# A change to a kernel

A Trainium2 kernel in raw Bass. Each change is traced through the code before it is run; then its result is given, and at the end why.

## The inputs

The reference program's inputs, by name, type and shape:

~~~text
L0_attn_x: float32 [1, 2048, 256]
L0_attn_W_qkv: float32 [256, 768]
L0_attn_W_o: float32 [256, 256]
L0_ffn_w_gate_up: float32 [2048, 256]
L0_ffn_w_proj: float32 [256, 1024]
L1_attn_Wq: float32 [256, 256]
L1_attn_bq: float32 [256]
L1_attn_Wk: float32 [256, 256]
L1_attn_bk: float32 [256]
L1_attn_Wv: float32 [256, 256]
L1_attn_bv: float32 [256]
L1_attn_Wo: float32 [256, 256]
L1_attn_bo: float32 [256]
L1_ffn_w_gate: float32 [256, 1024]
L1_ffn_w_up: float32 [256, 1024]
L1_ffn_w_down: float32 [1024, 256]
~~~

## The kernel

This version passes the check below. Parts that the changes do not touch are left out, as marked.

~~~python
from collections import namedtuple
from contextlib import ExitStack
import numpy as np
import concourse.bass as bass
from concourse import mybir
F32 = mybir.dt.float32
F32R = mybir.dt.float32r
BF16 = mybir.dt.bfloat16
ALU = mybir.AluOpType
ACT = mybir.ActivationFunctionType
AX = mybir.AxisListType
P = 128
TOK = 2048
D = 256
NT = TOK // P
BLK = 512
NB = TOK // BLK
TPB = BLK // P
KD = D // P
HEADS = 16
HD = D // HEADS
HID = 4 * D
NCH = HID // P
GCH = 4
GROUP = 64
HG = 4
NG = HEADS // HG
VW = 32
SROWS = 6 * HD
# ... lines 30 to 32 left out
RMS_EPS = float(np.finfo(np.float32).eps)
NEG = -3.0e38
def ds(a, n):
    return bass.ds(a, n)
# ... lines 37 to 47 left out
def blocks_of(eng, body):
    body(0)
    with eng.Fori(1, NB - 1) as b:
        body(b)
    body(NB - 1)
def is_first(b):
    return isinstance(b, int) and b == 0
def is_last(b):
    return isinstance(b, int) and b == NB - 1
LN_SEMS = "stat aggr var rstd xn tr xhi xlo"
def dve_layernorm(e, g, s, b):
    for j in range(TPB):
        ins = e.bn_stats(g.stats[:, j, :], g.x[:, ds(b * TPB + j, 1), :].rearrange("p a d -> p (a d)"))
    ins.then_inc(s.stat, 1)
    e.wait_ge(s.stat, b + 1)
    e.tensor_copy(g.fence[:, 0:1], g.stats[:, 0, 0:1])
    for j in range(TPB):
        ins = e.bn_aggr(g.mv[:, j, :], g.stats[:, j, :])
    ins.then_inc(s.aggr, 1)
# ... lines 67 to 71 left out
    for j in range(TPB):
        ins = e.tensor_scalar(g.xn[:, j, :], g.x[:, ds(b * TPB + j, 1), :].rearrange("p a d -> p (a d)"),
                              g.mv[:, j, 0:1], g.rstd[:, j:j + 1], ALU.subtract, ALU.mult)
    ins.then_inc(s.xn, 1)
# ... lines 76 to 78 left out
def pe_transpose(e, g, s, b, src):
    for k in range(KD):
        for j in range(TPB):
            ins = e.transpose(g.ps[:, k, j * P:(j + 1) * P], src(j, k), g.ident[:, :])
    ins.then_inc(s.tr, 1)
def act_hi(e, g, s, b):
    e.wait_ge(s.tr, b + 1)
    for k in range(KD):
        e.activation(g.xh[:, k, :], g.ps[:, k, :], ACT.Copy).then_inc(s.xhi, 1)
def dve_lo(e, g, s, b):
    for k in range(KD):
        e.wait_ge(s.xhi, b * KD + k + 1)
        e.tensor_tensor(g.xl[:, k, :], g.ps[:, k, :], g.xh[:, k, :].bitcast(F32), ALU.subtract).then_inc(s.xlo, 1)
def setup_phase(nc, g, a):
    NW = KD * 2 * HID + NCH * D
    C = 512
    with ExitStack() as ctx:
        s = named(g, nc, "set", "cst xin w wb ab sums sc pos neg wh df done misc")
        raw = ctx.enter_context(nc.sbuf_tensor("set_raw", [P, NW], F32))
        wb = ctx.enter_context(nc.sbuf_tensor("set_wb", [P, NW], BF16))
        ab = ctx.enter_context(nc.sbuf_tensor("set_abs", [P, NW], BF16))
# ... lines 100 to 129 left out
        def _(e):
            e.wait_ge(s.cst, 17)
            for c in range(n):
# ... lines 133 to 135 left out
                e.matmul(g.ps[:, c % 4, :], ones[:, :], ab[:, c * C:(c + 1) * C],
                         start=True, stop=True).then_inc(s.sums, 1)
        @block.vector
        def _(e):
            e.wait_ge(s.cst, 16)
            e.tensor_copy(g.identb[:, :], g.ident[:, :])
            e.tensor_copy(g.later[:, :], g.cst[:, 2 * P + BLK:3 * P + BLK])
            e.tensor_copy(ones[:, :], g.cst[:, P + BLK:2 * P + BLK]).then_inc(s.cst, 1)
            for c in range(n):
# ... lines 145 to 147 left out
                e.tensor_scalar(sc[:, cs], g.ps[:, c % 4, :], 1.0 / GROUP, 1e-8, ALU.mult, ALU.max).then_inc(s.sc, 1)
# ... lines 149 to 161 left out
                e.tensor_tensor(g.wt[:, cs], wb[:, cs], pos[:, h, :], ALU.add).then_inc(s.done, 1)
            e.wait_ge(s.done, n)
def split_phase(nc, g, name, loads, small=()):
    with ExitStack() as ctx:
        s = named(g, nc, name, "w hi lo sm")
        widths = [int(np.prod(dims)) for _, dims, _, _ in loads]
        raw = ctx.enter_context(nc.sbuf_tensor(f"{name}_raw", [P, sum(widths)], F32))
# ... lines 169 to 171 left out
        def pieces():
            for i, w in enumerate(widths):
# ... lines 174 to 176 left out
        def _(e):
            for i, (dram, dims, _, _) in enumerate(loads):
# ... lines 179 to 189 left out
        def _(e):
            for q, (i, c, m) in enumerate(pieces()):
                e.wait_ge(s.hi, q + 1)
                ins = e.tensor_tensor(loads[i][3][:, c:c + m], raw[:, offs[i] + c:offs[i] + c + m],
                                      loads[i][2][:, c:c + m].bitcast(F32), ALU.subtract)
                ins.then_inc(s.lo, 1)
            e.wait_ge(s.lo, q + 1)
def ffn_phase(nc, g, name, ternary, out=None):
    names = LN_SEMS + " gu silu mul hhi hlo dnh dn res"
    names += " sq sqc ms inv" if ternary else " abs cmp sum rank keep"
    names += " out" if out is not None else ""
    with ExitStack() as ctx:
        s = named(g, nc, name, names)
        def sb(n, shape, dt):
            return ctx.enter_context(nc.sbuf_tensor(f"{name}_{n}", shape, dt))
# ... lines 205 to 226 left out
        def _(e):
            def gate_up(b, u):
                for i in range(GCH):
# ... lines 230 to 235 left out
                    for half in range(2):
                        col = half * HID + (u * GCH + i) * P
                        todo = [(k, w, x) for k in range(KD) for w, x in terms]
                        for q, (k, w, x) in enumerate(todo):
                            ins = e.matmul(g.ps[:, slot + half, :], w_up[w][:, k, col:col + P], xp[x][:, k, :],
                                           start=q == 0, stop=q == len(todo) - 1)
                    ins.then_inc(s.gu, 1)
            def down(b, u):
# ... lines 244 to 248 left out
                for j in range(TPB):
                    todo = [(i, w, x) for i in range(GCH) for w, x in terms]
                    for q, (i, w, x) in enumerate(todo):
                        ins = e.matmul(g.ps[:, 4 + j, 0:D], hp[x][:, u, i, j * P:(j + 1) * P], w_dn[w][:, u * GCH + i, :],
                                       start=u == 0 and q == 0, stop=u == 1 and q == len(todo) - 1,
                                       skip_group_check=True)
                    if ternary:
                        ins = e.matmul(g.ps[:, 4 + j, D:D + 1], ssq[:, u, j * P:(j + 1) * P], g.one_col[:, :],
                                       start=False, stop=u == 1, skip_group_check=True)
                    if u == 1:
                        ins.then_inc(s.dn, 1)
                if u == 0:
                    ins.then_inc(s.dnh, 1)
# ... lines 262 to 266 left out
            def body(b):
                gate_up(b, 0)
                if not is_first(b):
                    down(b - 1, 1)
                gate_up(b, 1)
                if not is_last(b):
                    transposes(b + 1)
                down(b, 0)
            transposes(0)
            blocks_of(e, body)
            down(NB - 1, 1)
        @block.scalar
        def _(e):
            def silu(b, u, i):
# ... lines 281 to 284 left out
                e.activation(sil[:, i % 2, :], g.ps[:, 2 * (i % 2), :], ACT.Silu).then_inc(s.silu, 1)
# ... lines 286 to 304 left out
            def body(b):
                for u in range(2):
                    for i in range(GCH):
                        silu(b, u, i)
                        if i:
                            side(b, u, i - 1)
                        if not ternary and i >= 2 and not (is_first(b) and u == 0):
                            for m in (2 * i - 4, 2 * i - 3):
                                hi(b if u else b - 1, 1 - u, m)
                    side(b, u, GCH - 1)
                    if u == 1 and not is_last(b):
                        act_hi(e, g, s, b + 1)
            act_hi(e, g, s, 0)
            blocks_of(e, body)
            if not ternary:
                for i in range(GCH):
                    hi(NB - 1, 1, i)
        @block.vector
        def _(e):
            def multiply(b, u, i):
# ... lines 325 to 330 left out
                e.tensor_tensor(h32[:, u, i, :], sil[:, i % 2, :], g.ps[:, 2 * (i % 2) + 1, :], ALU.mult).then_inc(s.mul, 1)
            PAIRS = [(0, 1), (0, 2), (0, 3), (1, 2), (1, 3), (2, 3)]
            def compare(b, u):
                e.wait_ge(s.abs, b * NCH + u * GCH + GCH)
                for q, (i, j) in enumerate(PAIRS):
                    ins = e.tensor_tensor(win[:, q, :], ab[:, u, i, :], ab[:, u, j, :], ALU.is_ge)
                ins.then_inc(s.cmp, 1)
# ... lines 338 to 355 left out
            def residual(b):
                if ternary:
                    for j in range(TPB):
                        if j == 0:
                            e.wait_ge(s.dn, b * TPB + TPB)
                        ins = e.tensor_scalar(ms[:, j:j + 1], g.ps[:, 4 + j, D:D + 1], 4.0 / HID, 4.0 * RMS_EPS,
                                              ALU.mult, ALU.add)
                    ins.then_inc(s.ms, 1)
                    e.wait_ge(s.inv, b + 1)
                for j in range(TPB):
                    if not ternary:
                        e.wait_ge(s.dn, b * TPB + j + 1)
                    xt = g.x[:, ds(b * TPB + j, 1), :].rearrange("p a d -> p (a d)")
                    ins = e.scalar_tensor_tensor(out=xt, in0=g.ps[:, 4 + j, 0:D], scalar=inv[:, j:j + 1] if ternary else 0.5,
                                                 in1=xt, op0=ALU.mult, op1=ALU.add)
                ins.then_inc(s.res, 1)
            def body(b):
                for u in range(2):
                    pb = b if u else b - 1
                    for i in range(GCH):
                        multiply(b, u, i)
                        if not ternary and not (is_first(b) and u == 0):
                            if i == 0:
                                compare(pb, 1 - u)
                            if i == 1:
                                sums(pb, 1 - u)
                                keep(pb, 1 - u, 0)
                                keep(pb, 1 - u, 1)
                            if i == 2:
                                keep(pb, 1 - u, 2)
                                keep(pb, 1 - u, 3)
                        if u == 1 and i == 1 and not is_first(b):
                            residual(b - 1)
                    if u == 0 and not is_last(b):
                        dve_layernorm(e, g, s, b + 1)
                if not is_last(b):
                    dve_lo(e, g, s, b + 1)
            dve_layernorm(e, g, s, 0)
            dve_lo(e, g, s, 0)
            blocks_of(e, body)
            if not ternary:
                compare(NB - 1, 1)
                sums(NB - 1, 1)
                for i in range(GCH):
                    keep(NB - 1, 1, i)
            residual(NB - 1)
            e.wait_ge(s.res, NB)
        @block.gpsimd
        def _(e):
# ... lines 405 to 418 left out
            def body(b):
                for u in range(2):
                    for i in range(GCH):
                        if ternary:
                            lo(b, u, i)
                        elif not (is_first(b) and u == 0):
                            lo(b if u else b - 1, 1 - u, i)
                        if ternary and u == 1 and i == 0 and not is_first(b):
                            inverse(b - 1)
                    if u == 0 and not is_last(b):
                        pool_rstd(e, g, s, b + 1)
            pool_rstd(e, g, s, 0)
            blocks_of(e, body)
            if ternary:
                inverse(NB - 1)
            else:
                for i in range(GCH):
                    lo(NB - 1, 1, i)
        if out is not None:
            @block.sync
            def _(e):
                for b in range(NB):
# ... lines 441 to 443 left out
                e.wait_ge(s.out, 16 * NB)
def qkv_phase(nc, g, name, rope, a):
    names = LN_SEMS + " qk p0 r1 p1 p2 v vev vtab vinit cp0 cp1 vd kl" + (" z za zb zc tab sw0 sw1" if rope else "")
    with ExitStack() as ctx:
        s = named(g, nc, name, names)
        def sb(n, shape, dt):
            return ctx.enter_context(nc.sbuf_tensor(f"{name}_{n}", shape, dt))
# ... lines 451 to 454 left out
        vst = sb("vst", [P, TPB, HEADS, VW], F32)
# ... lines 456 to 462 left out
        krows = g.krows
        sw = [s.sw0, s.sw1] if rope else None
        cp = [s.cp0, s.cp1]
        block = ctx.enter_context(nc.Block())
        @block.tensor
        def _(e):
# ... lines 469 to 471 left out
            def body(b):
                e.wait_ge(s.xlo, b * KD + KD)
                for m in range(NM):
                    if not is_first(b):
                        e.wait_ge(s.r1, (b - 1) * NM + m + 1)
                    todo = [(k, w, x) for k in range(KD) for w, x in terms]
                    for q, (k, w, x) in enumerate(todo):
                        ins = e.matmul(g.ps[:, 2 + m, :], wq[w][:, k, m * P:(m + 1) * P], xp[x][:, k, :],
                                       start=q == 0, stop=q == len(todo) - 1)
                    ins.then_inc(s.qk, 1)
                if not is_first(b):
                    e.wait_ge(s.vev, 2 * b)
                for j in range(TPB):
                    dst = g.ps[:, 6 + j // 2, (j % 2) * D:(j % 2 + 1) * D]
                    todo = [(k, w, x) for k in range(KD) for w, x in terms]
                    for q, (k, w, x) in enumerate(todo):
                        ins = e.matmul(dst, xp[x][:, k, j * P:(j + 1) * P], wq[w][:, k, 2 * D:3 * D],
                                       start=q == 0, stop=not rope and q == len(todo) - 1)
                    if rope:
                        ins = e.matmul(dst, g.one_row[:, :], g.brow[:, 0:D], start=False, stop=True)
                    if j % 2:
                        ins.then_inc(s.v, 1)
                if not is_last(b):
                    transposes(b + 1)
            transposes(0)
            blocks_of(e, body)
        @block.scalar
        def _(e):
            def body(b):
                for m in range(NM):
                    n = b * NM + m
                    h = m % 2
                    e.wait_ge(s.qk, n + 1)
                    if rope:
                        if not (is_first(b) and m < 2):
                            e.wait_ge(s.zc, n - 1)
                            e.wait_ge(sw[h], 32 * (2 * b + m // 2))
                        e.activation(z[:, h, :], g.ps[:, 2 + m, :], ACT.Identity, bias=g.bqk[:, m:m + 1]).then_inc(s.z, 1)
                        src = z[:, h, :]
                        e.wait_ge(s.zc, n + 1)
                    else:
                        src = g.ps[:, 2 + m, :]
                    if not (is_first(b) and m < 2):
                        e.wait_ge(cp[h], 16 * (2 * b + m // 2))
                    e.activation(parts[:, h, 0, :], src, ACT.Copy).then_inc(s.p0, 1)
                for v in range(2):
                    e.wait_ge(s.v, b * 2 + v + 1)
                    if v == 0:
                        if is_first(b):
                            e.wait_ge(s.vinit, 1)
                        else:
                            e.wait_ge(s.vd, 16 * b)
                    e.activation(vst[:, 2 * v:2 * v + 2, :, 0:HD],
                                 g.ps[:, 6 + v, :].rearrange("p (j h d) -> p j h d", j=2, d=HD), ACT.Copy).then_inc(s.vev, 1)
                if not is_last(b):
                    act_hi(e, g, s, b + 1)
            act_hi(e, g, s, 0)
            blocks_of(e, body)
        @block.vector
        def _(e):
            def body(b):
                for m in range(NM):
                    n = b * NM + m
                    h = m % 2
                    if rope:
                        if m == 0:
                            e.wait_ge(s.tab, 32 * b + 32)
                        e.wait_ge(s.z, n + 1)
                        e.wait_ge(sw[h], 32 * (2 * b + m // 2 + 1))
                        e.tensor_tensor(z[:, h, :], z[:, h, :], cs[:, 0, :], ALU.mult).then_inc(s.za, 1)
                        e.wait_ge(s.za, n + 1)
                        e.wait_ge(s.zb, n + 1)
                        e.tensor_tensor(z[:, h, :], z[:, h, :], zs[:, h, :], ALU.add).then_inc(s.zc, 1)
                        src = z[:, h, :]
                    else:
                        src = g.ps[:, 2 + m, :]
                    e.wait_ge(s.p0, n + 1)
                    if not (is_first(b) and m < 2):
                        e.wait_ge(s.p2, n - 1)
                    e.tensor_tensor(rem[:, h, :], src, parts[:, h, 0, :], ALU.subtract).then_inc(s.r1, 1)
                    e.wait_ge(s.r1, n + 1)
                    e.tensor_copy(parts[:, h, 1, :], rem[:, h, :]).then_inc(s.p1, 1)
                if not is_last(b):
                    dve_layernorm(e, g, s, b + 1)
                    dve_lo(e, g, s, b + 1)
            dve_layernorm(e, g, s, 0)
            dve_lo(e, g, s, 0)
            blocks_of(e, body)
        @block.gpsimd
        def _(e):
            e.memset(vst[:, :, :, HD + 1:VW], 0.0)
            e.memset(vst[:, :, :, HD:HD + 1], 1.0).then_inc(s.vinit, 1)
            def body(b):
                for m in range(NM):
                    n = b * NM + m
                    h = m % 2
                    if rope:
                        if m == 0:
                            e.wait_ge(s.tab, 32 * b + 32)
                        e.wait_ge(sw[h], 32 * (2 * b + m // 2 + 1))
                        e.tensor_tensor(zs[:, h, :], zs[:, h, :], cs[:, 1, :], ALU.mult).then_inc(s.zb, 1)
                    e.wait_ge(s.p1, n + 1)
                    e.tensor_tensor(parts[:, h, 2, :], rem[:, h, :], parts[:, h, 1, :], ALU.subtract).then_inc(s.p2, 1)
                if not is_last(b):
                    pool_rstd(e, g, s, b + 1)
            pool_rstd(e, g, s, 0)
            blocks_of(e, body)
        @block.sync
        def _(e):
            e.dma_start(g.kt[SROWS:krows, :, :], a["kx"][0:krows - SROWS]).then_inc(s.vtab, 16)
            def body(b):
                if rope:
                    if not is_first(b):
                        e.wait_ge(s.zc, b * NM)
                        e.wait_ge(s.zb, b * NM)
                    for t in range(2):
                        e.dma_start(cs[:, t, :], a["rope"][t, :, ds(b * BLK, BLK)]).then_inc(s.tab, 16)
                for m in range(NM):
                    n = b * NM + m
                    h = m % 2
                    if rope:
                        e.wait_ge(s.z, n + 1)
                        if not (is_first(b) and m < 2):
                            e.wait_ge(s.zc, n - 1)
                        for t in range(2):
                            e.dma_start(zs[t:P:2, h, :], z[1 - t:P:2, h, :]).then_inc(sw[h], 16)
                    e.wait_ge(s.p2, n + 1)
                    dst = a["qk_scratch"][:, m // 2, h * P:(h + 1) * P, ds(b * BLK, BLK)]
                    e.dma_start(dst.rearrange("a p t -> p a t"), parts[:, h, :, :]).then_inc(cp[h], 16)
                e.wait_ge(s.vev, 2 * b + 2)
                e.dma_start(a["v_scratch"][:, ds(b * TPB, TPB), :],
                            vst[:, :, :, :].rearrange("p j h w -> p j (h w)")).then_inc(s.vd, 16)
                for h in range(2):
                    e.wait_ge(cp[h], 32 * b + 32)
                for sec in range(6):
                    e.dma_start(g.kt[sec * HD:(sec + 1) * HD, :, ds(b * BLK, BLK)],
                                a["qk_scratch"][K_PARTS[sec], 1, :, ds(b * BLK, BLK)].rearrange("(h d) t -> d h t", d=HD)).then_inc(s.kl, 16)
            for b in range(NB):
                body(b)
            e.wait_ge(s.kl, 96 * NB)
            e.wait_ge(s.vd, 16 * NB)
            e.wait_ge(s.vtab, 16)
            for h in range(2):
                e.wait_ge(cp[h], 32 * NB)
def attention_phase(nc, g, name, a, qx):
    names = "ql vl0 vl1 vl2 vl3 amm mx cfin cp ct ctc cdma st ex pv ose ot ri y"
    with ExitStack() as ctx:
        s = named(g, nc, name, names)
        def sb(n, shape, dt):
            return ctx.enter_context(nc.sbuf_tensor(f"{name}_{n}", shape, dt))
        krows = g.krows
        xrows = krows - SROWS
        qt = sb("qt", [krows, HEADS, BLK], BF16)
        vg = sb("vg", [P, NT, HG * VW], F32)
        pr = sb("probs", [P, 2, HG, BLK], F32)
        junk = sb("junk", [P, TPB, BLK], BF16)
        mp = sb("maxima", [P, HG * TPB, NB], F32)
        cneg = sb("cneg", [P, HG, TPB], F32)
        crem = sb("crem", [P, HG, TPB], F32)
        crow = sb("crow", [P, TPB, 3 * HG], BF16)
        ctt = sb("ct", [3 * HG, BLK], BF16)
        osb = sb("o", [P, BLK], F32)
# ... lines 634 to 640 stand in the diff
        def n_units(qb, hg):
            return sum(NG * TPB * (q + 1) for q in range(qb)) + hg * (TPB * (qb + 1))
        def n_max(qb, hg):
# ... lines 644 to 653 stand in the diff
                else:
# ... lines 655 to 660 stand in the diff
        @block.tensor
        def _(e):
            def max_product(qb, hg, k, item):
# ... lines 664 to 674 stand in the diff
                e.matmul(g.ps[:, 5 + k % 3, 0:w], qt[:, ds(hg * HG + h, 1), t * P:(t + 1) * P].rearrange("p a t -> p (a t)"),
                         g.kt[0:krows, ds(hg * HG + h, 1), c * BLK:c * BLK + w].rearrange("p a t -> p (a t)"),
                         start=True, stop=True).then_inc(s.amm, 1)
            def scores(qb, hg, u, pair):
                kt, off = key_tiles(qb)[u]
                un = n_units(qb, hg) + u
                if u == 0 and pair == 0:
                    e.wait_ge(s.cdma, 16 * (step(qb, hg) + 1))
                if not (qb == 0 and isinstance(hg, int) and hg == 0 and u == 0):
                    e.wait_ge(s.ex, 2 * un - 1 + pair)
                for x in range(2):
                    h = 2 * pair + x
                    if u < TPB:
                        e.matmul(g.ps[:, h, off:off + P], g.identb[:, :], g.later[:, :], start=True, stop=False,
                                 skip_group_check=True)
                    ins = e.matmul(g.ps[:, h, off:BLK], g.kt[0:krows, ds(hg * HG + h, 1), kt * P:(kt + 1) * P].rearrange("p a t -> p (a t)"),
                                   qt[:, ds(hg * HG + h, 1), off:BLK].rearrange("p a t -> p (a t)"),
                                   start=u >= TPB, stop=True, skip_group_check=u < TPB)
                ins.then_inc(s.st, 1)
            def values(qb, hg, u):
                kt, off = key_tiles(qb)[u]
                tiles = TPB * (qb + 1)
                un = n_units(qb, hg) + u
                e.wait_ge(s.ex, 2 * un + 2)
# ... lines 699 to 706 stand in the diff
                ins.then_inc(s.pv, 1)
            def maxima_rows(qb, hg):
                e.wait_ge(s.cfin, step(qb, hg) + 1)
# ... lines 710 to 726 stand in the diff
                        if what < 2 and u + 1 < tiles:
                            scores(qb, hg, u + 1, what)
                        elif what == 2 and u >= 0:
                            values(qb, hg, u)
# ... lines 731 to 755 stand in the diff
                        e.wait_ge(s.amm, n + k + 1)
                        e.tensor_copy(g.fence[:, k % 4:k % 4 + 1], g.mhalf[:, 0:1])
                    w = BLK if c < qb else (t + 1) * P
                    src = g.ps[:, 5 + k % 3, 0:w]
                    dst = mp[:, h * TPB + t, c:c + 1]
                    if c < qb:
                        e.tensor_reduce(dst, src, AX.X, ALU.max).then_inc(s.mx, 1)
# ... lines 763 to 774 stand in the diff
                e.wait_ge(s.cp, 4 * st + 2)
                e.tensor_tensor(crem[:, :, :], cneg[:, :, :], cr[:, 0], ALU.subtract).then_inc(s.cp, 1)
                e.wait_ge(s.cp, 4 * st + 3)
# ... lines 778 to 803 stand in the diff
                e.dma_start(qt[SROWS:SROWS + 3, ds(hg * HG, HG), :], ctt[:, :]).then_inc(s.cdma, 16)
            def body(qb, hg, nqb, nhg):
                for u, (kt, off) in enumerate(key_tiles(qb)):
                    un = n_units(qb, hg) + u
                    for pair in range(2):
                        e.wait_ge(s.st, 2 * un + pair + 1)
                        if pair == 0 and not (qb == 0 and isinstance(hg, int) and hg == 0 and u < 2):
# ... lines 811 to 822 stand in the diff
        @block.sync
        def _(e):
            def load_q(qb, hg, n):
                for sec in range(6):
                    e.dma_start(qt[sec * HD:(sec + 1) * HD, ds(hg, n), :],
                                a["qk_scratch"][Q_PARTS[sec], 0, ds(hg * HD, n * HD), qb * BLK:(qb + 1) * BLK]
                                .rearrange("(h d) t -> d h t", d=HD)).then_inc(s.ql, 16)
                e.dma_start(qt[SROWS:krows, ds(hg, n), :], qx[0:xrows, ds(hg, n), qb * BLK:(qb + 1) * BLK]).then_inc(s.ql, 16)
            def load_v(j, hg):
                e.dma_start(vg[:, j * TPB:(j + 1) * TPB, :],
                            a["v_scratch"][:, j * TPB:(j + 1) * TPB, ds(hg * HG * VW, HG * VW)]).then_inc(vl[j], 16)
            def body(qb, hg, nqb, nhg):
                st = step(qb, hg)
                if nqb is not None:
                    order = [nqb] + list(range(nqb))
                    for j in order:
                        if j <= qb:
                            used = TPB if j == qb else TPB + TPB * (j + 1)
                            e.wait_ge(s.pv, n_units(qb, hg) + used)
# ... lines 842 to 851 stand in the diff
def project_phase(nc, g, name, bias):
    with ExitStack() as ctx:
        s = named(g, nc, name, "tr xhi xlo o res")
        def sb(n, shape, dt):
            return ctx.enter_context(nc.sbuf_tensor(f"{name}_{n}", shape, dt))
        g.xh, g.xl = sb("xh", [P, KD, BLK], F32R), sb("xl", [P, KD, BLK], F32R)
        wo = [t[:, :].rearrange("p (k n) -> p k n", k=KD) for t in (g.wo_h, g.wo_l)]
        xp = [g.xh, g.xl]
        block = ctx.enter_context(nc.Block())
        @block.tensor
        def _(e):
            def transposes(b):
                pe_transpose(e, g, s, b, lambda j, k: g.y[:, b * TPB + j, k * P:(k + 1) * P])
            for b in range(NB):
                if b:
                    e.wait_ge(s.xlo, b * KD)
                transposes(b)
                e.wait_ge(s.xlo, b * KD + KD)
                if b:
                    e.wait_ge(s.res, b)
                for j in range(TPB):
                    todo = [(k, w, x) for k in range(KD) for w, x in [(0, 0), (0, 1), (1, 0)]]
                    for q, (k, w, x) in enumerate(todo):
                        ins = e.matmul(g.ps[:, 4 + j, 0:D], xp[x][:, k, j * P:(j + 1) * P], wo[w][:, k, :],
                                       start=q == 0, stop=not bias and q == len(todo) - 1)
                    if bias:
                        ins = e.matmul(g.ps[:, 4 + j, 0:D], g.one_row[:, :], g.brow[:, D:2 * D], start=False, stop=True)
                    ins.then_inc(s.o, 1)
        @block.scalar
        def _(e):
            with e.Fori(0, NB) as b:
                act_hi(e, g, s, b)
        @block.vector
        def _(e):
            with e.Fori(0, NB) as b:
                dve_lo(e, g, s, b)
                for j in range(TPB):
                    e.wait_ge(s.o, b * TPB + j + 1)
                    xt = g.x[:, ds(b * TPB + j, 1), :].rearrange("p a d -> p (a d)")
                    ins = e.tensor_tensor(xt, g.ps[:, 4 + j, 0:D], xt, ALU.add)
                ins.then_inc(s.res, 1)
            e.wait_ge(s.res, NB)
def build(nc, a, out):
    with ExitStack() as ctx:
        def sb(n, shape, dt, c=ctx):
            return c.enter_context(nc.sbuf_tensor(n, shape, dt))
        g = Shared()
        g.sems = []
        g.ps = ctx.enter_context(nc.psum_tensor("psum", [P, 8, 512], F32))
        g.x = sb("x_resident", [P, NT, D], F32)
        g.cst = sb("consts", [P, 3 * P + BLK], F32)
        g.ident = g.cst[:, 0:P]
        g.identb, g.later = sb("identb", [P, P], BF16), sb("later", [P, P], BF16)
        g.mhalf, g.one_col, g.one_row = sb("mhalf", [P, TPB], F32), sb("one_col", [P, 1], F32), sb("one_row", [1, P], F32)
        g.stats, g.mv = sb("stats", [P, TPB, 6], F32), sb("mv", [P, TPB, 2], F32)
        g.var, g.rstd, g.fence = sb("var", [P, TPB], F32), sb("rstd", [P, TPB], F32), sb("fence", [P, 4], F32)
        def attention(name, rope, loads, small):
            with ExitStack() as c:
                g.krows = SROWS + (3 if rope else 3 + 12)
                g.y = sb(f"{name}_y", [P, NT, D], F32, c)
                g.wo_h, g.wo_l = sb(f"{name}_wo_h", [P, KD * D], F32R, c), sb(f"{name}_wo_l", [P, KD * D], F32R, c)
                if rope:
                    g.bqk, g.brow = sb("bqk", [P, 4], F32, c), sb("brow", [1, 2 * D], F32, c)
                with ExitStack() as c2:
                    g.kt = sb(f"{name}_kt", [g.krows, HEADS, TOK], BF16, c2)
                    with ExitStack() as c3:
                        g.wqkv_h = sb(f"{name}_wqkv_h", [P, KD * 3 * D], F32R, c3)
                        g.wqkv_l = sb(f"{name}_wqkv_l", [P, KD * 3 * D], F32R, c3)
                        split_phase(nc, g, f"{name}_w", loads(g), small(g))
                        qkv_phase(nc, g, f"{name}_qkv", rope, a)
                    attention_phase(nc, g, f"{name}_att", a, a["qx_rope"] if rope else a["qx_alibi"])
                project_phase(nc, g, f"{name}_out", rope)
        def kmajor(ap):
            return ap.rearrange("(k p) n -> p k n", p=P)
# ... lines 926 to 943 left out
def shape_constants():
    f32 = np.float32
    bf = np.dtype("bfloat16")
    ident = np.eye(P, dtype=f32)
# ... lines 948 to 951 left out
    consts = np.concatenate([ident, mask, groups, np.where(q > k, f32(NEG), f32(0)).astype(f32)], axis=1)
    slope = (f32(4) * f32(2) ** (f32(-8) / np.arange(1, HEADS + 1, dtype=f32))).astype(f32)
# ... lines 954 to 960 left out
    kx = np.zeros((15, HEADS, TOK), f32)
    qx = np.zeros((15, HEADS, TOK), f32)
    kx[0:3] = 1
    for n, p in enumerate(parts):
        p = p.astype(f32)[:, None]
        r = 3 + 4 * n
        kx[r], qx[r] = high, p
        kx[r + 1], qx[r + 1] = p, -high
        kx[r + 2], qx[r + 2] = low, p
        kx[r + 3], qx[r + 3] = p, -low
    theta = np.power(f32(10000.0), np.repeat(-np.arange(0, HD, 2, dtype=f32) / f32(HD), 2)).astype(f32)
    angle = (np.arange(TOK, dtype=f32)[:, None] * theta[None, :]).astype(f32)
    sign = np.where(np.arange(HD) % 2 == 0, f32(-1), f32(1))
    rope = np.stack([np.tile(np.cos(angle).T, (P // HD, 1)), np.tile((np.sin(angle) * sign).T, (P // HD, 1))])
    return {"consts": consts, "kx": kx.astype(bf), "qx_alibi": qx.astype(bf), "qx_rope": np.zeros((3, HEADS, TOK), bf),
            "rope": rope.astype(f32)}
def kernel(**inputs):
# ... lines 978 to 981 left out
    i = {n: _np.asarray(v) for n, v in inputs.items()}
# ... lines 983 to 996 left out
    arrays = {n: _np.ascontiguousarray(v) for n, v in arrays.items()}
    nc = _bacc.Bacc("TRN2", target_bir_lowering=False, num_devices=1)
    a = {n: nc.dram_tensor(f"in_{n}", v.shape, _mybir.dt.from_np(v.dtype), kind="ExternalInput").ap() for n, v in arrays.items()}
    a["qk_scratch"] = nc.dram_tensor("qk_scratch", (3, 2, D, TOK), BF16, kind="Internal").ap()
    a["v_scratch"] = nc.dram_tensor("v_scratch", (P, NT, HEADS * VW), F32, kind="Internal").ap()
    out = nc.dram_tensor("out_x", (TOK, D), _mybir.dt.float32, kind="ExternalOutput").ap()
    build(nc, a, out)
    r = _run(nc, [{f"in_{n}": v for n, v in arrays.items()}], core_ids=[0])
    return r.results[0]["out_x"].reshape(1, TOK, D)
~~~

## The check

Each version is built for the chip and then run in the instruction-level simulator with its race detector on. The run must end, and the outputs must be finite and agree with the reference within bounds. A version can fail by a data race, a semaphore race, a deadlock, NaN or inf, wrong values, a read of memory that it has not written, or a refusal by the build. The simulator fills memory that was never written with NaN and refuses most reads of bytes that still belong to an earlier tile. The race detector takes semaphore waits and drains, with what follows from them, as order. Queue order serves between TensorE's matmuls and transposes, except in the row-tile case below; on another engine it does not order a compute instruction's write after an earlier compute instruction's read, whatever the distance. It also counts as data races, when nothing orders them, two engines on one PSUM bank and 32-partition quadrant, reads included; two matmuls from different row tiles of one tiling mode into one bank and quadrant; and two Pool instructions in which different Q7 cores both read or both write the same 16 partitions, the cores being counted from each operand's start partition. A wait on an engine's compute instruction covers its earlier compute instructions. Most reads of SBUF or PSUM bytes last written under another tensor's name are refused, padding included.

## Change 1, to the kernel above

~~~diff
--- before.py
+++ after.py
@@ -634,7 +634,7 @@
         rinv = sb("rinv", [P, TPB, HG], F32)
         vl = [s.vl0, s.vl1, s.vl2, s.vl3]
         psb = g.ps[:, 5, :].bitcast(BF16)
-        ps_o = g.ps[:, 6, :].rearrange("p (t c) -> p t c", t=TPB)
+        ps_o = g.ps[:, 4, :].rearrange("p (t c) -> p t c", t=TPB)
         mask = g.cst[:, P:P + BLK]
         QLOAD = 7 * 16
         LEAD = 6
@@ -644,10 +644,18 @@
             return sum(NG * HG * TPB * (q + 1) for q in range(qb)) + hg * (HG * TPB * (qb + 1))
         def step(qb, hg):
             return NG * qb + hg
+        def very_first(qb, hg):
+            return qb == 0 and isinstance(hg, int) and hg == 0
+        def q_loaded(qb, hg):
+            if qb == 0:
+                return QLOAD if very_first(qb, hg) else 2 * QLOAD
+            return QLOAD * (2 + NG * (qb - 1) + hg + 1)
         def steps(eng, body):
             body(0, 0, 0, 1)
             for qb in range(NB):
-                with eng.Fori(0 if qb else 1, NG - 1) as hg:
+                if qb:
+                    body(qb, 0, qb, 1)
+                with eng.Fori(1, NG - 1) as hg:
                     body(qb, hg, qb, hg + 1)
                 if qb < NB - 1:
                     body(qb, NG - 1, qb + 1, 0)
@@ -655,6 +663,12 @@
                     body(qb, NG - 1, None, None)
         def key_tiles(qb):
             return [(TPB * qb + r, r * P) for r in range(TPB)] + [(t, 0) for t in range(TPB * qb)]
+        def max_done(qb, nqb, at):
+            if nqb is None:
+                return 0
+            n = HG * TPB * (nqb + 1)
+            last = 3 * TPB * (qb + 1) - 4 - (3 if qb else 1)
+            return min(n, LEAD + -(-(n - LEAD) * at // last))
         def max_items(qb):
             return [(h, t, c) for h in range(HG) for t in range(TPB) for c in range(qb + 1)]
         block = ctx.enter_context(nc.Block())
@@ -664,11 +678,9 @@
                 h, t, c = item
                 n = n_max(qb, hg)
                 if k == 0:
-                    e.wait_ge(s.ql, QLOAD + (QLOAD * (NG * (qb - 1) + hg + 1) if qb else 0))
-                    if not (qb == 0 and isinstance(hg, int) and hg == 0):
+                    e.wait_ge(s.ql, q_loaded(qb, hg))
+                    if not very_first(qb, hg):
                         e.wait_ge(s.ctc, step(qb, hg))
-                if k == 1 and not (qb == 0 and isinstance(hg, int) and hg <= 1):
-                    e.wait_ge(s.y, step(qb, hg) - 1)
                 if k >= 3:
                     e.wait_ge(s.mx, n + k - 2)
                 w = BLK if c < qb else (t + 1) * P
@@ -699,8 +711,8 @@
                 if u % TPB == 0:
                     j = kt // TPB
                     e.wait_ge(vl[j], 16 * (step(qb, hg) - NG * j + 1))
-                if u == 0 and not (qb == 0 and isinstance(hg, int) and hg == 0):
-                    e.wait_ge(s.ose, step(qb, hg))
+                if u == 0 and not very_first(qb, hg):
+                    e.wait_ge(s.y, step(qb, hg))
                 for h in range(HG):
                     ins = e.matmul(g.ps[h * VW:(h + 1) * VW, 4, off:BLK], vg[:, kt, h * VW:(h + 1) * VW],
                                    pr[:, u % 2, h, off:BLK], start=u == 0, stop=qb == 0 or u == tiles - 1, skip_group_check=True)
@@ -710,17 +722,21 @@
                 for t in range(TPB):
                     ins = e.transpose(psb[0:3 * HG, t * P:(t + 1) * P], crow[:, t, :], g.identb[:, :])
                 ins.then_inc(s.ct, 1)
+            def output(st):
+                e.wait_ge(s.ose, st)
+                for t in range(TPB):
+                    ins = e.transpose(ps_o[:, t, :], osb[:, t * P:(t + 1) * P], g.ident[:, :])
+                ins.then_inc(s.ot, 1)
             def body(qb, hg, nqb, nhg):
                 items = max_items(nqb) if nqb is not None else []
                 tiles = TPB * (qb + 1)
-                places = 3 * tiles
                 done = 0
-                def advance(upto):
+                def advance(at):
                     nonlocal done
-                    while done < min(upto, len(items)):
+                    while done < max_done(qb, nqb, at):
                         max_product(nqb, nhg, done, items[done])
                         done += 1
-                advance(LEAD)
+                advance(0)
                 at = 0
                 for u in range(-1, tiles):
                     for what in range(3):
@@ -731,25 +747,21 @@
                         else:
                             continue
                         at += 1
-                        advance(LEAD + -(-(len(items) - LEAD) * at // places))
-                advance(len(items))
-                if nqb is not None:
-                    maxima_rows(nqb, nhg)
-                if nqb is None:
-                    e.wait_ge(s.y, step(qb, hg))
-                e.wait_ge(s.ose, step(qb, hg) + 1)
-                for t in range(TPB):
-                    ins = e.transpose(ps_o[:, t, :], osb[:, t * P:(t + 1) * P], g.ident[:, :])
-                ins.then_inc(s.ot, 1)
+                        advance(at)
+                        if at == 2 and not very_first(qb, hg):
+                            output(step(qb, hg))
+                    if u == tiles - 3 and nqb is not None:
+                        maxima_rows(nqb, nhg)
             for k, item in enumerate(max_items(0)):
                 max_product(0, 0, k, item)
             maxima_rows(0, 0)
             steps(e, body)
+            output(NG * NB)
         @block.vector
         def _(e):
-            def maxima(qb, hg):
+            def maxima(qb, hg, first, end):
                 n = n_max(qb, hg)
-                for k, (h, t, c) in enumerate(max_items(qb)):
+                for k, (h, t, c) in list(enumerate(max_items(qb)))[first:end]:
                     if c < qb:
                         e.wait_ge(s.amm, n + k + 1 + (c == qb - 1))
                     elif qb == 0:
@@ -763,12 +775,13 @@
                     else:
                         e.tensor_tensor_reduce(out=junk[:, t, 0:w], in0=src, in1=mask[:, BLK - w:BLK], scale=1.0, scalar=NEG,
                                                op0=ALU.add, op1=ALU.max, accum_out=dst).then_inc(s.mx, 1)
-                e.wait_ge(s.mx, n + HG * TPB * (qb + 1))
+            def finish_maxima(qb, hg):
+                e.wait_ge(s.mx, n_max(qb, hg) + HG * TPB * (qb + 1))
                 st = step(qb, hg)
                 e.tensor_reduce(cneg[:, :, :].rearrange("p h t -> p (h t)"), mp[:, :, 0:qb + 1], AX.X, ALU.max,
                                 negate=True).then_inc(s.cp, 1)
                 e.wait_ge(s.cp, 4 * st + 1)
-                if not (qb == 0 and isinstance(hg, int) and hg == 0):
+                if not very_first(qb, hg):
                     e.wait_ge(s.ct, st)
                 cr = crow[:, :, :].rearrange("p t (a h) -> p a h t", a=3)
                 e.tensor_copy(cr[:, 0], cneg[:, :, :]).then_inc(s.cp, 1)
@@ -778,26 +791,37 @@
                 e.tensor_copy(cr[:, 1], crem[:, :, :]).then_inc(s.cp, 1)
                 e.wait_ge(s.cp, 4 * st + 4)
                 e.tensor_tensor(cr[:, 2], crem[:, :, :], cr[:, 1], ALU.subtract).then_inc(s.cfin, 1)
-            def body(qb, hg, nqb, nhg):
-                if nqb is not None:
-                    maxima(nqb, nhg)
-                st = step(qb, hg)
-                e.wait_ge(s.ot, st + 1)
+            def normalise(st, qb, hg):
+                e.wait_ge(s.ot, st)
                 po = ps_o.rearrange("p t (h w) -> p t h w", h=HG)
                 e.reciprocal(rinv[:, :, :], po[:, :, :, HD]).then_inc(s.ri, 1)
-                e.wait_ge(s.ri, st + 1)
+                e.wait_ge(s.ri, st)
                 yv = g.y[:, TPB * qb:TPB * (qb + 1), ds(hg * HG * HD, HG * HD)].rearrange("p t (h d) -> p t h d", h=HG)
                 e.tensor_tensor(yv, po[:, :, :, 0:HD], rinv[:, :, :].unsqueeze(3).broadcast_to([P, TPB, HG, HD]),
                                 ALU.mult).then_inc(s.y, 1)
-            maxima(0, 0)
+            def body(qb, hg, nqb, nhg):
+                early = max_done(qb, nqb, 2)
+                if nqb is not None:
+                    maxima(nqb, nhg, 0, early)
+                if not very_first(qb, hg):
+                    if isinstance(hg, int) and hg == 0:
+                        normalise(step(qb, hg), qb - 1, NG - 1)
+                    else:
+                        normalise(step(qb, hg), qb, hg - 1)
+                if nqb is not None:
+                    maxima(nqb, nhg, early, None)
+                    finish_maxima(nqb, nhg)
+            maxima(0, 0, 0, None)
+            finish_maxima(0, 0)
             steps(e, body)
+            normalise(NG * NB, NB - 1, NG - 1)
             e.wait_ge(s.y, NG * NB)
         @block.scalar
         def _(e):
             def rows(qb, hg):
                 st = step(qb, hg)
                 e.wait_ge(s.ct, st + 1)
-                if not (qb == 0 and isinstance(hg, int) and hg == 0):
+                if not very_first(qb, hg):
                     e.wait_ge(s.cdma, 16 * st)
                 e.activation(ctt[:, :], psb[0:3 * HG, 0:BLK], ACT.Copy).then_inc(s.ctc, 1)
                 e.wait_ge(s.ctc, st + 1)
@@ -811,12 +835,12 @@
                             e.wait_ge(s.pv, un - 1)
                         e.activation(pr[:, u % 2, 2 * pair:2 * pair + 2, off:BLK], g.ps[:, 2 * pair:2 * pair + 2, off:BLK],
                                      ACT.Exp, scale=HD ** -0.5).then_inc(s.ex, 1)
+                    if u == TPB * (qb + 1) - 2 and nqb is not None:
+                        rows(nqb, nhg)
                 e.wait_ge(s.pv, n_units(qb, hg) + TPB * (qb + 1))
-                if not (qb == 0 and isinstance(hg, int) and hg == 0):
+                if not very_first(qb, hg):
                     e.wait_ge(s.ot, step(qb, hg))
                 e.activation(osb[:, :], g.ps[:, 4, :], ACT.Copy).then_inc(s.ose, 1)
-                if nqb is not None:
-                    rows(nqb, nhg)
             rows(0, 0)
             steps(e, body)
             e.wait_ge(s.cdma, 16 * NG * NB)
@@ -842,10 +866,11 @@
                         load_v(j, nhg)
                 if qb < NB - 1:
                     e.wait_ge(s.st, 2 * n_units(qb, hg) + 2 * TPB * (qb + 1))
-                    e.wait_ge(s.ql, QLOAD * st + QLOAD)
+                    e.wait_ge(s.ql, QLOAD * (st + 2))
                     load_q(qb + 1, hg * HG, HG)
             load_v(0, 0)
-            load_q(0, 0, HEADS)
+            load_q(0, 0, HG)
+            load_q(0, HG, HEADS - HG)
             for st in range(NB * NG):
                 last = st == NB * NG - 1
                 body(st // NG, st % NG, None if last else (st + 1) // NG, None if last else (st + 1) % NG)
~~~

### Trace

1. Hunks in order:
   - `ps_o` moves from bank 6 to bank 4.
   - New helpers `very_first` and `q_loaded`. `steps` peels `body(qb, 0, qb, 1)`. `max_done` paces the products.
   - `max_product` waits on `q_loaded` and loses its `s.y` wait at k == 1.
   - `values` at u == 0 waits on `s.y` in place of `s.ose`.
   - PE `output(st)` moves into the next step at `at == 2`, and `maxima_rows` moves to `u == tiles - 3`.
   - DVE splits `maxima` and adds `finish_maxima` and a delayed `normalise`.
   - ACT issues `rows` after `u == tiles - 2`.
   - Sync waits `s.ql` at `QLOAD * (st + 2)`. The first load becomes `load_q(0, 0, HG)` and `load_q(0, HG, HEADS - HG)`.

2. Bank 4. `values` of step s-1 fills it, and ACT copies it to `osb` after `s.pv`, then raises `s.ose` to s. In step s PE runs `e.wait_ge(s.ose, st)` and transposes into bank 4. DVE reads it after `e.wait_ge(s.ot, st)` and raises `s.y` to s. `values` at u == 0 then waits `s.y >= s`. With s = 1 the counts are ose 1, ot 1, y 1. At the end `output(16)` waits ose 16, and `normalise(16, ...)` waits ot 16. PE, ACT and DVE are never in the bank unordered. The next group's u == 0 matmuls have start=True over columns 0:512 in every 32-row quadrant, so old bits do not matter.

3. Is `osb` overwritten while the transposes read it? ACT waits `s.ot >= step` before its copy. In step 1 that is ot 1, raised by `output(1)`. Closed. For `rinv`, `output(s+1)` follows `values` of step s, which waited y >= s, so the next reciprocal is ordered after the last read.

4. Banks 5 to 7. At k == 0 the product waits `s.ctc >= step`, so ACT's last `psb` read is over. At k = 1 and 2, banks 6 and 7 held the previous step's products. `maxima_rows` waited `s.cfin`, which follows DVE's wait on all of `s.mx`. `ps_o` no longer uses bank 6, so dropping the y wait there is covered.

5. Are all products issued before `maxima_rows`? After u = tiles-3, `at` is 3·tiles-4. For qb 0, tiles is 4, at is 8 and `last` is 12-4-1 = 7. For qb 1, at is 20 and `last` 17. For qb 3, at is 44 and `last` 41. `max_done` has reached n each time.

6. Can DVE's split deadlock? `early = max_done(qb, nqb, 2)` gives:
   - (0,0): 9
   - (0,1): 14
   - (1,1): 10
   - (1,2): 11
   - (2,2): 9
   - (2,3): 10
   - (3,3): 9

   A maximum with c == nqb-1 waits one product further. Only (1,2) ends on such an item: index 10 has c = 1 and waits for product 11. PE issues `output` and then advances at at = 3 to 6+ceil(126/17) = 14 products. Product 11 needs mx of only n+9. This comes before `values(0)`, which needs y. DVE finishes item 10, normalises and goes on. Item 11 (c = 2) is covered by item 10's wait. No cycle.

7. ACT `rows` after u = tiles-2. PE issued scores(tiles-2) before `maxima_rows`, so ACT can reach `rows`. `maxima_rows` waits only on DVE, whose products are all issued. Scores(tiles-1) comes afterwards and needs earlier exponentials only. The `ctt` DMA writes `qt` rows 96 to 98 of heads `nhg`, while the current scores read heads `hg`, which are disjoint. The products that read those rows were finished before cfin. `crow` is guarded by `s.ct >= st` and `ctt` by `s.cdma >= 16 * st`.

8. Loop peeling. `normalise` with literal hg 0 targets (qb-1, 3). A register hg or 3 targets (qb, hg-1). For qb = 0, body 0 is `very_first` and skips it; the register loop covers 1 and 2, then 3 is literal. `step` runs 0 to 15 once each, and `normalise` covers outputs 1 to 16.

9. The `s.ql` counts. Each `load_q` issues seven DMAs of +16, that is 112. Start-up now issues two groups back to back:
   `load_q(0, 0, HG)`
   `load_q(0, HG, HEADS - HG)`
   No wait stands between them. In total 14 DMAs can raise `s.ql`, up to 224. PE's first product runs `e.wait_ge(s.ql, q_loaded(qb, hg))` with `very_first` true, so the threshold is 112.

10. Does issue order make 112 mean "the first group has landed"? All 14 go through the sync queue. The Trainium skill's DMA page says completion is not FIFO per issuing engine. It also says that when DMAs in flight share one semaphore, later engine completions can fill an earlier threshold. Six loads of the first group plus one of the second give 6·16 + 16 = 112, with a load of heads 0 to 3 still in flight. PE then reads `qt[:, ds(hg * HG + h, 1), t * P:(t + 1) * P]`, all krows partitions, for head 0. Partial sums do it too, since each DMA adds its 16 in pieces.

11. Could some other wait hold either side back? Sync issues the second group straight after the first. Its next waits are in `body(0, ...)`, after both groups. PE's first `max_product(0, 0, 0, ...)` has no ctc wait, because it is `very_first`, and no other wait involves the q loads. Nothing orders the second group's increments with the wait at 112. Before the change one group of seven was in flight and later loads came behind `e.wait_ge(s.ql, QLOAD * st + QLOAD)`, so 112 meant all seven.

12. Later `s.ql` thresholds. Step 1 waits 224. Body 0 of sync waits `QLOAD * (0 + 2)` = 224 before issuing the third group, so 224 is unambiguous. Step 4 (qb 1, hg 0) waits 112·3 = 336, and the fourth group waits for 336 first. A middle one: qb 2, hg 1 needs 112·(2+4+1+1) = 896, issued in body st = 5, whose own wait is 112·7 = 784. These close. Only the 112 threshold is exposed.

13. Weighing. Banks, pacing, the DVE split and the peeled loops close. The start-up wait at 112 can be met by increments of either of two unordered groups, on every schedule that reaches it, at the start of the first attention phase. The same gap also leaves the matmul's read of `qt` unordered with its load, but the underlying report is a wait met by different increments. The forecast is a semaphore race on `s.ql`.

Verdict before the run: it fails with a semaphore race (chance of passing: 6 in 100).

### Result

The version failed with a semaphore race.

~~~text
SemaphoreRace: PE (I-2211) waits for semaphore $158 l0_att_ql >= 112, which can be met by SP (I-10136) (incremented it to 16), SP (I-10137) (incremented it to 32), SP (I-10138) (incremented it to 48), SP (I-10139) (incremented it to 64), SP (I-10140) (incremented it to 80), SP (I-10141) (incremented it to 96), SP (I-10142) (incremented it to 112) and also by SP (I-10141) (incremented it to 96), SP (I-10142) (incremented it to 112), SP (I-10143) (incremented it to 128), SP (I-10144) (incremented it to 144), SP (I-10145) (incremented it to 160), SP (I-10146) (incremented it to 176), SP (I-10147) (incremented it to 192): on hardware the wait may pass after either.
~~~

## Trying a fix

Steps 9 to 11 found it: `l0_att_ql` >= 112 is met by the first seven loads, I-10136 to I-10142, or by I-10141 to I-10147, five of them from the second group. A repair can order the second group after the first; a wait between the two calls does.

~~~diff
--- before.py
+++ after.py
@@ -871,4 +871,5 @@
             load_v(0, 0)
             load_q(0, 0, HG)
+            e.wait_ge(s.ql, QLOAD)
             load_q(0, HG, HEADS - HG)
             for st in range(NB * NG):
~~~

The second group's increments now follow the seven that the wait at 112 counts, so that count has one meaning and orders the first reads of `qt`. Body 0 still waits for 224 before the third group, and later thresholds keep their arithmetic. The new wait needs only loads already issued, so it adds no cycle. The remaining risk is a second fault in the bank 4 hand-off or pacing; the counts recounted there close. Chance of passing: 89 in 100.

The patched version passed the check.

The run confirms that one wait between the two groups is enough for this check; the patched version was not run on a chip. The patch cures the fault and keeps PE's start on 112. It gives up having both first groups in flight together. A second semaphore for `load_q(0, HG, HEADS - HG)`, with the `s.ql` waits of PE and of the sync queue changed to match, would keep that overlap. No other hunk was tested alone.

## Why change 1 failed

Step 10 takes from the Trainium skill's DMA page that a later DMA's completions can fill an earlier threshold. So a threshold on a shared semaphore names no particular DMAs unless the increments it does not count are ordered after the wait, or after the increments it counts. A chip could therefore multiply stale `qt` bytes. Before the change, `load_q(0, 0, HEADS)` was the only initial group and 112 its full total.

The trace in hindsight. Steps 9 to 11 decided it, and they hold. Step 10's mix of six and one is as valid as the message's two and five. The bank 4 reuse, the DVE split and the moved `rows` remain in the patched version, so the simulator accepts them there; the pass says nothing more about a chip. The unordered `qt` read named in step 13 is the same fault, absent from the patched version.

To carry over. For each wait for at least a count, check that every increment it does not count is ordered after the wait or after the increments it does count. Two groups of DMAs that share a semaphore, with no wait between them, do not give that order to a threshold below the combined total. Giving the second group its own semaphore, or issuing it only after a wait for the first group's full count, are two ways to mend it.
